# A change to a kernel

A Trainium2 kernel in raw Bass. Each change is traced through the code before it is run; then its result is given, and at the end why.

## The inputs

From the reference program:

~~~python
kernel_name = 'mk_adaln_attn_ffn_d2_seqx_r4_0f3c48'
~~~

The reference program's inputs, by name, type and shape:

~~~text
x: float32 [4, 512, 512]
fside_BxSxS_0: float32 [4, 512, 512]
cond_512: float32 [4, 128]
L0_cond_w: float32 [512]
L0_cond_u: float32 [512]
L0_attn_Wq: float32 [512, 512]
L0_attn_Wk: float32 [512, 512]
L0_attn_Wv: float32 [512, 512]
L0_attn_Wo: float32 [512, 512]
L0_attn_bo: float32 [512]
L0_cond2_w: float32 [512]
L0_cond2_u: float32 [512]
L0_ffn_rg_w: float32 [16, 512]
L0_ffn_ru_w: float32 [16, 512]
L0_ffn_extra_scale: float32 [16]
L0_ffn_extra_bias: float32 [16]
L0_ffn_Wg: float32 [16, 352, 512]
L0_ffn_Wu: float32 [16, 352, 512]
L0_ffn_Wd: float32 [16, 512, 352]
L0_ffn_Sg: float32 [704, 512]
L0_ffn_Su: float32 [704, 512]
L0_ffn_Sd: float32 [512, 704]
L1_cond_w: float32 [512]
L1_cond_u: float32 [512]
L1_attn_conv_w: float32 [512, 1, 4]
L1_attn_conv_b: float32 [512]
L1_attn_xproj_w: float32 [160, 512]
L1_attn_dtproj_w: float32 [512, 128]
L1_attn_dtproj_b: float32 [512]
L1_attn_A_log: float32 [512, 16]
L1_attn_D_skip: float32 [512]
L1_cond2_w: float32 [512]
L1_cond2_u: float32 [512]
L1_ffn_conv_w: float32 [512, 2]
L1_ffn_Wq: float32 [512, 256]
L1_ffn_Wk: float32 [512, 256]
L1_ffn_Wv: float32 [512, 512]
L1_ffn_Wg: float32 [512, 512]
L1_ffn_router_w: float32 [16, 32, 2]
L1_ffn_Wout: float32 [512, 512]
~~~

## The kernel

This version passes the check below. Parts that the changes do not touch are left out, as marked.

~~~python
from contextlib import ExitStack
import concourse.bass as bass
from concourse import mybir
F32 = mybir.dt.float32
I32 = mybir.dt.int32
U32 = mybir.dt.uint32
BF16 = mybir.dt.bfloat16
ALU = mybir.AluOpType
ACT = mybir.ActivationFunctionType
AX = mybir.AxisListType
ZERO = 1
P = 128
NB = 4
T = 512
C = 512
NC = C // P
NT = T // P
NK = NB * NC
NLAYER = 4
HEADS = 16
DH = C // HEADS
HG = P // DH
MASKED = -1.0e30
NS = 16
DTR = 128
EPS = 1e-5
E = 16
TOPK = 4
I = 352
# ... lines 30 to 32 left out
NBLK = NTOK * TOPK // P + E
# ... lines 34 to 40 left out
        self.eng, self.sem, self.base, self.n = eng, sem, 0, 0
# ... lines 42 to 45 left out
    def sync(self):
        self.eng.wait_ge(self.sem, ZERO + self.base + self.n)
    def enter(self, i, per_iteration):
        self.outer = (self.base, self.n, per_iteration)
        self.base, self.n = self.base + self.n + i * per_iteration, 0
    def leave(self, iterations):
        base, n, per = self.outer
        assert self.n == per, (self.n, per)
        self.base, self.n = base, n + per * iterations
def build(nc, io):
    ctx = ExitStack()
    with ctx:
        fresh = []
        def sem(name, stack=None):
            fresh.append((stack or ctx).enter_context(nc.semaphore(name)))
            return fresh[-1]
        def plain_sem(name):
            return ctx.enter_context(nc.semaphore(name))
# ... lines 64 to 70 left out
        def sb(name, shape, dt=F32, stack=None):
            return (stack or ctx).enter_context(nc.sbuf_tensor(name, shape, dt))
# ... lines 73 to 81 left out
        X = sb("X", [P, NK * T])
        ident = sb("ident", [P, P])
# ... lines 84 to 86 left out
        psum = [ctx.enter_context(nc.psum_tensor(f"bank{i}", [P, T], F32)) for i in range(8)]
        Xe = nc.dram_tensor("Xe_scratch", [NBLK * P, C], F32, kind="Internal").ap()
        Ye = nc.dram_tensor("Ye_scratch", [NBLK * P, C], F32, kind="Internal").ap()
        G_dram = nc.dram_tensor("G_scratch", [NLAYER * NK, P, T], F32, kind="Internal").ap()
# ... lines 91 to 120 left out
        def wkv_vector(dve, m, s, lk, own, euv_here=False):
# ... lines 122 to 263 left out
        attention(nc, io, {**locals(), "sem": stage_sem, "pair": lambda n: [stage_sem(n + "0"), stage_sem(n + "1")]})
# ... lines 265 to 269 left out
    sb, sem, pair, X, ident, psum, G_dram = (g[k] for k in ("sb", "sem", "pair", "X", "ident", "psum", "G_dram"))
# ... lines 271 to 287 left out
        gt = sb("gt", [P, NC * T], stack=st)
# ... lines 289 to 317 left out
        USES = 20 // 2
# ... lines 319 to 322 left out
                def load_g(k):
                    sp.dma_start(gt[:].rearrange("p (c t) -> p c t", c=NC),
                                 G_dram[k:k + NC].rearrange("c p t -> p c t")).then_inc(a_g, 16)
# ... lines 326 to 414 left out
                def row(b):
                    pe.wait_ge(a_r, ZERO + b + 1)
                    pe.wait_ge(a_w[0], ZERO + 16)
                    for tt in range(NT):
                        project(b, use_v[tt], lambda c: r[:, c, tt * P:tt * P + P], lambda c: wv[:, c, :])
                    for part in range(2):
                        pe.wait_ge(a_w[1 + part], ZERO + 16)
                        project_qk(b, 0, part)
                    for s in range(STEPS + 4):
                        if s < STEPS:
                            scores(b, s)
                        if 2 <= s < STEPS + 2:
                            transposes(b, s - 2)
                        if s >= 4:
                            context(b, s - 4)
                        if s % 16 == 7 and s > 16:
                            turn(b, s // 16 - 1)
                        if s % 16 in (8, 10) and s // 16 + 1 < NC:
                            project_qk(b, s // 16 + 1, s % 16 // 10)
                    turn(b, NC - 1)
                    use = use_t[NC - 1]
                    pe.wait_ge(a_pf[use % 2], ZERO + b * USES + use // 2 + 1)
                    pe.wait_ge(a_w[3], ZERO + 16)
                    for m in range(NC):
                        project(b, use_o[m], lambda c: wo[:, c, m * P:m * P + P], lambda c: cT[:, c, :])
# ... lines 440 to 444 left out
                def evict(b, use, out, scale=1.0):
                    act.wait_ge(a_pr[use % 2], ZERO + b * USES + use // 2 + 1)
                    act.activation(out, ps_p[use % 2][:], ACT.Copy, scale=scale).then_inc(a_pf[use % 2], 1)
# ... lines 448 to 459 left out
                def sigmoid(b):
                    act.activation(r[:].rearrange("p c t -> p (c t)"), X[:, bass.ds(b * NC * T, NC * T)], ACT.Sigmoid
                                   ).then_inc(a_sig, 1)
# ... lines 463 to 503 left out
                def gated(b):
                    dve.wait_ge(a_g, ZERO + b * 16 + 16)
                    dve.wait_ge(a_sig, ZERO + b + 1)
                    dve.tensor_tensor(r[:].rearrange("p c t -> p (c t)"), r[:].rearrange("p c t -> p (c t)"), gt[:],
                                      ALU.mult).then_inc(a_r, 1)
# ... lines 509 to 563 left out
def experts(nc, io, g):
    sb, sem, pair, X, ident, psum, G_dram = (g[k] for k in ("sb", "sem", "pair", "X", "ident", "psum", "G_dram"))
# ... lines 566 to 568 left out
    with ExitStack() as keep:
        endm = sb("endm", [P, E + WBUF], I32, stack=keep)
        slot = sb("slot", [P, NBLK], I32, stack=keep)
# ... lines 572 to 586 left out
        m_sc = g["plain_sem"]("m_sc")
# ... lines 588 to 591 left out
        b_w = g["plain_sem"]("b_w")
        g["start"]()
        with ExitStack() as st:
# ... lines 595 to 606 left out
            before = sb("before", [P, P], stack=st)
# ... lines 608 to 623 left out
            with nc.Block() as block:
                @block.sync
                def _(sp):
                    def load_g(b):
                        sp.dma_start(R[:, b * NC:b * NC + NC, :],
                                     G_dram[NK + b * NC:NK + b * NC + NC].rearrange("c p t -> p c t")
                                     ).then_inc(m_g[b], 16)
# ... lines 631 to 756 left out
                def _(dve):
# ... lines 758 to 770 left out
                    def add_shared(b):
                        for c in range(NC):
# ... lines 773 to 775 left out
                            dve.tensor_tensor(xk, xk, ps_y[p][:], ALU.add).then_inc(s_yf[p], 1)
# ... lines 777 to 801 left out
                    dve.tensor_scalar(flat["M"], flat["rank"], TOPK - 0.5, None, ALU.is_lt).then_inc(m_M, 1)
# ... lines 803 to 849 left out
        GW, DW = NC * I, len(IJ) * C
        UN = 4
        with ExitStack() as st:
# ... lines 853 to 862 left out
            ps_x, ps_g, ps_u, ps_h, ps_y = psum[0:2], psum[2:4], psum[4:6], psum[6], psum[7]
# ... lines 864 to 866 left out
            with nc.Block() as block:
                @block.sync
                def _(sp):
                    def load(n, m, p):
                        sp.wait_ge(b_tx[p], ZERO + m)
                        sp.dma_start(xg[p][:], Xe[bass.ds(n * P, P)]).then_inc(b_x[p], 16)
                    def store(n, p):
                        sp.wait_ge(b_ye, ZERO + n + 1)
                        sp.dma_start(Ye[bass.ds(n * P, P)], ys[p][:]).then_inc(b_st[p], 16)
# ... lines 876 to 902 left out
                    for p in range(2):
                        sp.wait_ge(b_st[p], ZERO + 16 * NBLK // 2)
                        sp.wait_ge(g["wk_store"][p], ZERO + 16 * 2 * NK)
                @block.gpsimd
                def _(pool):
                    def load(e, s, first=False):
                        if not first:
                            done = pool.value_load(endm[0:1, bass.ds(e, 1)], min_val=0, max_val=NBLK)
                            pool.wait_ge(b_y, ZERO + done)
# ... lines 912 to 930 left out
                def _(pe):
                    def turn_x(n, m, p):
                        pe.wait_ge(b_x[p], ZERO + m * 16 + 16)
                        pe.wait_ge(b_xt[p], ZERO + m)
                        for c in range(NC):
                            mm = pe.transpose(ps_x[p][:, c * P:c * P + P], xg[p][:, c * P:c * P + P], ident[:])
                        mm.then_inc(b_tx[p], 1)
                    def gate(n, m, p, par):
                        pe.wait_ge(b_xt[p], ZERO + m + 1)
                        pe.wait_ge(b_h[p], ZERO + m)
                        for c in range(NC):
                            mm = pe.matmul(ps_g[p][:, 0:I], xgT[p][:, c, :], wg[:, bass.ds(par * GW + c * I, I)],
                                           start=c == 0, stop=c == NC - 1)
                        mm.then_inc(b_gate[p], 1)
                    def up(n, m, p, par):
                        for c in range(NC):
                            mm = pe.matmul(ps_u[p][:, 0:I], xgT[p][:, c, :], wu[:, bass.ds(par * GW + c * I, I)],
                                           start=c == 0, stop=c == NC - 1)
                        mm.then_inc(b_gu[p], 1)
                    def turn_h(n, m, p):
                        pe.wait_ge(b_h[p], ZERO + m + 1)
                        pe.wait_ge(b_hte, ZERO + n)
                        for j, (at, w) in enumerate(IJ):
                            mm = pe.transpose(ps_h[0:w, j * P:j * P + P], h[p][:, at:at + w], ident[:])
                        mm.then_inc(b_ht, 1)
                    def down(n, m, p, par):
                        pe.wait_ge(b_hte, ZERO + n + 1)
                        pe.wait_ge(b_ye, ZERO + n)
                        for j, (at, w) in enumerate(IJ):
                            mm = pe.matmul(ps_y[:], hT[p][0:w, j, :], wd[0:w, bass.ds(par * DW + j * C, C)],
                                           start=j == 0, stop=j == len(IJ) - 1)
                        mm.then_inc(b_y, 1)
                    def slot_of(n):
                        return pe.value_load(slot[0:1, bass.ds(n, 1)], min_val=0, max_val=WBUF - 1)
                    def body(i, first=False, last=False):
                        par = None if first else slot_of(i * UN - 1)
                        for q in range(UN):
                            n, m, p = i * UN + q, i * 2 + q // 2, q % 2
                            before = (n - 1, m - 1 + p, 1 - p, par)
# ... lines 970 to 976 left out
                            if q < UN - 1 or not last:
                                turn_x(n + 1, m + p, 1 - p)
                            if q or not first:
                                down(*before)
                    turn_x(0, 0, 0)
                    body(0, first=True)
                    with pe.Fori(1, NBLK // UN - 1) as i:
                        body(i)
                    body(NBLK // UN - 1, last=True)
# ... lines 986 to 988 left out
                def _(act):
                    def evict_x(n, m, p):
                        act.wait_ge(b_tx[p], ZERO + m + 1)
                        act.activation(xgT[p][:].rearrange("p c t -> p (c t)"), ps_x[p][:], ACT.Copy
                                       ).then_inc(b_xt[p], 1)
                    def evict_y(n, m, p):
                        act.wait_ge(b_y, ZERO + n + 1)
                        act.wait_ge(b_st[p], ZERO + m * 16)
                        act.activation(ys[p][:], ps_y[:], ACT.Copy).then_inc(b_ye, 1)
                    def body(i, tiles, first=False, last=False):
                        for q in range(UN):
# ... lines 1000 to 1002 left out
                            if q < UN - 1 or not last:
# ... lines 1004 to 1010 left out
                    with act.Fori(1, WITH) as i:
                        body(i, True)
                    with act.Fori(WITH, NBLK // UN - 1) as i:
                        body(i, False)
                    body(NBLK // UN - 1, False, last=True)
                    evict_y(NBLK - 1, NBLK // 2 - 1, 1)
                @block.vector
                def _(dve):
# ... lines 1019 to 1038 left out
                            dve.wait_ge(b_gu[p], ZERO + m + 1)
                            dve.tensor_tensor(h[p][:], sl[p][:], ps_u[p][:, 0:I], ALU.mult).then_inc(b_h[p], 1)
                            if tiles:
                                for _ in range(5):
                                    next(tile)
                    body(0, True, first=True)
                    for start, stop, tiles in ((1, WITH, True), (WITH, NBLK // UN - 1, False)):
                        with dve.Fori(start, stop) as i:
                            own.enter(i - start, UN + (2 * (g["WKV_OWN"] + 1) if tiles else 0))
                            body(i, tiles)
                            own.leave(stop - start)
                    body(NBLK // UN - 1, False)
                    evict_h(NBLK - 1, NBLK // 2 - 1, 1)
# ... lines 1052 to 1142 stand in the diff
                        pool.wait_ge(d_done[p], ZERO + t // NT)
                    for k in range(TOPK):
                        pool.indirect_dma_start(
# ... lines 1146 to 1163 stand in the diff
                    b, tt = t // NT, t % NT
                    pe.wait_ge(d_y[tt], 16 * TOPK * (b + 1))
                    pe.wait_ge(d_dg[tt], ZERO + TOPK * (b + 1))
                    if tt == 0 and b:
                        pe.wait_ge(d_x, ZERO + b * NC)
                    for c in range(NC):
                        for k in range(TOPK):
# ... lines 1171 to 1381 stand in the diff
                        dve.wait_ge(d_done[p], ZERO + b)
                    for k in range(TOPK):
# ... lines 1384 to 1401 stand in the diff
    L = NB
    DK = C // 2
    HK, HV = DK // HEADS, C // HEADS
    f_in, f_g, f_sig, f_r, f_cv, f_xs, f_own, f_o, f_std, f_sc, f_d, f_st, f_var, f_out = (
        sem(n) for n in ("f_in", "f_g", "f_sig", "f_r", "f_cv", "f_xs", "f_own", "f_o", "f_std", "f_sc", "f_d",
                         "f_st", "f_var", "f_out"))
    f_p, f_pf = ([sem(f"{n}{j}") for j in range(4)] for n in ("f_p", "f_pf"))
    f_wt = [sem(f"f_wt{j}") for j in range(4)]
    f_t, f_te, f_w = (pair(n) for n in ("f_t", "f_te", "f_w"))
    g["start"]()
    with ExitStack() as st:
        wqk, wv, wg, wo = (sb(f"f_w{n}", [P, NC, C], stack=st) for n in ("qk", "v", "g", "o"))
        gt = sb("f_gt", [P, NK, P], stack=st)
        r = sb("f_rt", [P, NK, P], stack=st)
        cv = sb("f_conv", [P, NK, P], stack=st)
        xs = sb("f_xst", [P, NK, P], stack=st)
# ... lines 1418 to 1426 left out
        xo = sb("f_xo", [P, NK, P], stack=st)
        cs = sb("f_cs", [P, 2, L, HK // 2], stack=st)
        taps = sb("f_taps", [P, NC, 2], stack=st)
# ... lines 1430 to 1436 left out
        ps_p, ps_t, ps_w = psum[0:4], psum[4:6], psum[6:8]
        JT = T // P
        with nc.Block() as block:
            @block.sync
            def _(sp):
                sp.dma_start(taps[:], io["ftaps"]).then_inc(f_in, 16)
                sp.dma_start(cs[:].rearrange("p a l d -> p (a l d)"), io["cs"].to_broadcast([P, 2 * L * HK // 2])
                             ).then_inc(f_in, 16)
                sp.dma_start(rr[:].rearrange("p a c -> p (a c)"), io["fr"].to_broadcast([P, 2 * C])).then_inc(f_in, 16)
                def load(t):
                    if t:
                        sp.wait_ge(f_r, ZERO + t)
                    sp.dma_start(gt[:], G_dram[3 * NK:4 * NK].rearrange("k p t -> p k t")[:, :, t * P:t * P + P]
                                 ).then_inc(f_g, 16)
                load(0)
                for i, (w, n) in enumerate(((wqk, "Wqk"), (wv, "fWv"), (wg, "fWg"), (wo, "fWout"))):
                    sp.dma_start(w[:], io[n].rearrange("(c p) n -> p c n", p=P)).then_inc(f_wt[i], 16)
                load(1)
                for t in range(JT):
# ... lines 1456 to 1458 left out
                    sp.dma_start(io["out"].rearrange("k p t -> p k t")[:, :, t * P:t * P + P], xo[:]
# ... lines 1460 to 1462 left out
            def _(pe):
                def project(t):
                    pe.wait_ge(f_xs, ZERO + t + 1)
                    for l in range(L):
                        for j, w in enumerate((wqk, wv, wg)):
# ... lines 1468 to 1472 left out
                            for c in range(NC):
                                mm = pe.matmul(ps_p[use % 4][:], xs[:, l * NC + c, :], w[:, c, :],
                                               start=c == 0, stop=c == NC - 1)
                            mm.then_inc(f_p[use % 4], 1)
                def output(t):
                    pe.wait_ge(f_o, ZERO + t + 1)
                    for l in range(L):
                        if t or l >= 2:
                            pe.wait_ge(f_te[l % 2], ZERO + t * 2 + l // 2)
                        for c in range(NC):
                            mm = pe.transpose(ps_t[l % 2][:, c * P:c * P + P], o[:, l, c * P:c * P + P], ident[:])
                        mm.then_inc(f_t[l % 2], 1)
                    for p in range(2):
                        pe.wait_ge(f_te[p], ZERO + t * 2 + 2)
                    for m in range(NC):
                        if t or m >= 2:
                            pe.wait_ge(f_out, ZERO + t * NC + m - 1)
                        for c in range(NC):
                            mm = pe.matmul(ps_w[m % 2][:], wo[:, c, m * P:m * P + P], oT[:, c, :],
                                           start=c == 0, stop=c == NC - 1)
                        mm.then_inc(f_w[m % 2], 1)
# ... lines 1494 to 1500 left out
            def _(act):
                def sigmoid(t):
                    if t:
                        act.wait_ge(f_cv, ZERO + t * 2 * NC)
                    act.activation(r[:], X[:].rearrange("p (k t) -> p k t", k=NK)[:, :, t * P:t * P + P], ACT.Sigmoid
                                   ).then_inc(f_sig, 1)
# ... lines 1507 to 1509 left out
                def evict(t, use):
                    l, j = use // 3, use % 3
                    act.wait_ge(f_p[use % 4], ZERO + t * 3 + use // 4 + 1)
                    if use == 0 and t >= 2:
                        act.wait_ge(f_o, ZERO + t - 1)
                    ps = ps_p[use % 4]
                    if j == 0:
                        act.activation(qk[t % 2][:, l, 0:DK], ps[:, 0:DK], ACT.Silu)
                        ins = act.activation(qk[t % 2][:, l, DK:], ps[:, DK:], ACT.Copy)
                    elif j == 1:
                        ins = act.activation(v[t % 2][:, l, :], ps[:], ACT.Copy)
                    else:
                        ins = act.activation(gate[t % 2][:, l, :], ps[:], ACT.Silu)
                    ins.then_inc(f_pf[use % 4], 1)
# ... lines 1524 to 1529 left out
                for t in range(JT):
                    for use in range(3 * L):
# ... lines 1532 to 1535 left out
                        if use == 5:
                            act.wait_ge(f_d, ZERO + t * 2 + 1)
                            act.activation(tiny["sc_"][:], tiny["ad"][:], ACT.Sigmoid).then_inc(f_sc, 1)
# ... lines 1539 to 1547 left out
                    for l in range(L):
                        act.wait_ge(f_t[l % 2], ZERO + t * 2 + l // 2 + 1)
                        act.activation(oT[:, :, l * P:l * P + P], ps_t[l % 2][:].rearrange("p (c t) -> p c t", c=NC),
                                       ACT.Copy).then_inc(f_te[l % 2], 1)
# ... lines 1552 to 1554 left out
            def _(dve):
# ... lines 1556 to 1564 left out
                def convolve(t):
                    dve.wait_ge(f_g, ZERO + t * 16 + 16)
                    dve.wait_ge(f_sig, ZERO + t + 1)
                    dve.tensor_tensor(r[:], r[:], gt[:], ALU.mult).then_inc(f_r, 1)
                    if t:
                        dve.wait_ge(f_xs, ZERO + t)
                    dve.wait_ge(f_r, ZERO + t + 1)
                    for c in range(NC):
                        dve.tensor_scalar(cv[:, c::NC, :], r[:, c::NC, :], taps[:, c, 1:2], None, ALU.mult
                                          ).then_inc(f_cv, 1)
                    dve.wait_ge(f_cv, ZERO + t * 2 * NC + NC)
                    for c in range(NC):
                        dve.scalar_tensor_tensor(cv[:, NC + c::NC, :], r[:, c:NK - NC:NC, :], taps[:, c, 0:1],
                                                 cv[:, NC + c::NC, :], ALU.mult, ALU.add).then_inc(f_cv, 1)
                def add(t, m):
                    dve.wait_ge(f_w[m % 2], ZERO + t * 2 + m // 2 + 1)
                    if m == 0 and t:
                        dve.wait_ge(f_st, ZERO + t * 16)
                    dve.tensor_tensor(xo[:, m::NC, :],
                                      X[:].rearrange("p (k t) -> p k t", k=NK)[:, m::NC, t * P:t * P + P],
                                      ps_w[m % 2][:].rearrange("p (l t) -> p l t", l=L), ALU.add).then_inc(f_out, 1)
# ... lines 1586 to 1706 left out
    io = {k: nc.dram_tensor("in_" + k, a.shape, mybir.dt.from_np(a.dtype), kind="ExternalInput").ap()
          for k, a in arrays.items()}
# ... lines 1709 to 1712 left out
~~~

## The check

Each version is built for the chip and then run in the instruction-level simulator with its race detector on. The run must end, and the outputs must be finite and agree with the reference within bounds. A version can fail by a data race, a semaphore race, a deadlock, NaN or inf, wrong values, a read of memory that it has not written, or a refusal by the build. The simulator fills memory that was never written with NaN and refuses most reads of bytes that still belong to an earlier tile.

## Change 1, to the kernel above

~~~diff
--- before.py
+++ after.py
@@ -1052,91 +1052,78 @@
                     g["own_after_blocks"] = own.n
 def state_space(nc, io, g):
     sb, sem, pair, X, ident, psum, G_dram = (g[k] for k in ("sb", "sem", "pair", "X", "ident", "psum", "G_dram"))
-    BC_dram = nc.dram_tensor("BC_scratch", [2 * NS, T], F32, kind="Internal").ap()
+    C_dram = nc.dram_tensor("C_scratch", [NS, T], F32, kind="Internal").ap()
     RING = 4
     TAPS = 4
-    ON_PE = 2
-    v_in, v_c, v_g, v_sig, v_r, v_u, v_x, v_dt, v_bc0, v_bcs0, v_bc, v_dl, v_abs, v_ln, v_du = (
-        sem(n) for n in ("v_in", "v_c", "v_g", "v_sig", "v_r", "v_u", "v_x", "v_dt", "v_bc0", "v_bcs0", "v_bc", "v_dl", "v_abs",
-                         "v_ln", "v_du"))
+    PAD = TAPS - 1
+    ALL = NB * NS
+    W_CONV, W_DT, W_DL, W_BC, USES = 0, NC, NC + 1, 2 * NC + 1, 2 * NC + 2
+    v_in, v_c, v_sig, v_r, v_u, v_x, v_bc, v_cst, v_du, v_dl, v_a, v_dg = (
+        sem(n) for n in ("v_in", "v_c", "v_sig", "v_r", "v_u", "v_x", "v_bc", "v_cst", "v_du", "v_dl", "v_a", "v_dg"))
+    v_g = [sem(f"v_g{b}") for b in range(NB)]
+    v_w, v_wf, v_soft, v_ln = (sem(n) for n in ("v_w", "v_wf", "v_soft", "v_ln"))
+    v_b, v_db = sem("v_b"), sem("v_db")
     v_ring = [sem(f"v_ring{j}") for j in range(RING)]
-    v_da, v_h, v_hc, v_y, v_out, v_a = (sem(n) for n in ("v_da", "v_h", "v_hc", "v_y", "v_out", "v_a"))
+    v_da, v_h, v_hc, v_y, v_out = (sem(n) for n in ("v_da", "v_h", "v_hc", "v_y", "v_out"))
     v_own = sem("v_own")
-    v_cv, v_uu, v_dg = (sem(n) for n in ("v_cv", "v_uu", "v_dg"))
-    v_bcs = g["plain_sem"]("v_bcs")
     d_dg, d_done = ([sem(f"{n}{j}") for j in range(NT)] for n in ("d_dg", "d_done"))
     d_y = [g["plain_sem"](f"d_y{j}") for j in range(NT)]
     d_x = sem("d_x")
     posk, wkk, Ye = g["posk"], g["wkk"], g["Ye"]
     g["start"]()
     with ExitStack() as st:
-        gt = sb("v_gt", [P, NC, T], stack=st)
+        R = sb("v_R", [P, NK, PAD + T], stack=st)
         sig = sb("v_sigx", [P, NC, T], stack=st)
-        r = sb("v_r", [P, NC, TAPS - 1 + T], stack=st)
         u = sb("v_u", [P, NC, T], stack=st)
         du = sb("v_dut", [P, NC, T], stack=st)
-        delta = sb("v_delta", [P, NC, T], stack=st)
-        soft = sb("v_soft", [P, NC, T], stack=st)
-        relu = sb("v_relu", [P, NC, T], stack=st)
+        delta = [sb(f"v_delta{j}", [P, NC, T], stack=st) for j in range(2)]
+        soft = [sb(f"v_soft{j}", [P, T], stack=st) for j in range(2)]
+        relu = [sb(f"v_relu{j}", [P, T], stack=st) for j in range(2)]
         dtT = sb("v_dtT", [P, T], stack=st)
-        bcT = sb("v_bcT", [2 * NS, T], stack=st)
-        ring = [sb(f"v_bc{j}", [P, 2, T], stack=st) for j in range(RING)]
-        dA, dBu, h, hC = ([sb(f"v_{n}{s}", [P, NC, T], stack=st) for s in range(2)] for n in ("dA", "dBu", "h", "hC"))
+        bcT = sb("v_bcT", [P, T], stack=st)
+        ring = [sb(f"v_c{j}", [P, T], stack=st) for j in range(RING)]
+        dA, h, hC = ([sb(f"v_{n}{s}", [P, NC, T], stack=st) for s in range(2)] for n in ("dA", "h", "hC"))
         xw = sb("v_xw", [P, NC, DTR + 2 * NS], stack=st)
         dw = sb("v_dw", [P, C], stack=st)
         taps = sb("v_taps", [P, NC, TAPS], stack=st)
         cvec = sb("v_cvec", [P, 3, NC], stack=st)
-        diag = sb("v_diag", [P, ON_PE, TAPS, P], stack=st)
+        diag = sb("v_diag", [P, NC, TAPS, P], stack=st)
         ddiag = sb("v_ddiag", [P, NC, P], stack=st)
         alog = sb("v_alog", [P, NC, NS], stack=st)
         aexp = sb("v_aexp", [P, NC, NS], stack=st)
         A = sb("v_A", [P, NC, NS], stack=st)
-        ps_y, ps_dt, ps_bc, ps_dl = psum[0:4], psum[4], psum[5], psum[6:8]
-        yk = [[a[:, k, :] for k in range(TOPK)] for a in (*h, *dBu)]
+        ps_y, ps_w, ps_b, ps_d = psum[0:4], psum[4], psum[5], psum[6:8]
+        yk = [[a[:, k, :] for k in range(TOPK)] for a in (*h, *hC)]
         dg = [[dA[j % 2][:, j // 2, k * P:(k + 1) * P] for k in range(TOPK)] for j in range(NT)]
         with nc.Block() as block:
             @block.sync
             def _(sp):
+                sp.dma_start(taps[:], io["taps"]).then_inc(v_in, 16)
+                sp.dma_start(cvec[:], io["cvec"]).then_inc(v_in, 16)
                 sp.dma_start(xw[:], io["xprojT"].rearrange("(c p) n -> p c n", p=P)).then_inc(v_in, 16)
                 sp.dma_start(dw[:], io["dtprojT"]).then_inc(v_in, 16)
-                sp.dma_start(taps[:], io["taps"]).then_inc(v_in, 16)
-                sp.dma_start(cvec[:], io["cvec"]).then_inc(v_in, 16)
                 sp.dma_start(alog[:], io["alog"]).then_inc(v_in, 16)
-                def load_g(b, first=False):
-                    if not first:
-                        sp.wait_ge(v_r, ZERO + b)
-                    sp.dma_start(gt[:], G_dram[bass.ds(b * NC + 2 * NK, NC)].rearrange("c p t -> p c t")
-                                 ).then_inc(v_g, 16)
-                def store_bc(b):
-                    sp.wait_ge(v_bc, ZERO + b * (NS // RING) * 16)
-                    for slot in v_ring:
-                        sp.wait_ge(slot, ZERO + b * (NS // RING) * 16)
-                    sp.dma_start(BC_dram, bcT[:]).then_inc(v_bcs, 16)
-                def row(after, first=False, last=False):
-                    if not last:
-                        load_g(after)
-                    b = after - 1
+                for b in range(NB):
+                    sp.dma_start(R[:, b * NC:b * NC + NC, PAD:],
+                                 G_dram[2 * NK + b * NC:2 * NK + b * NC + NC].rearrange("c p t -> p c t")
+                                 ).then_inc(v_g[b], 16)
+                for b in range(NB):
+                    sp.wait_ge(v_bc, ZERO + b + 1)
+                    if b:
+                        for slot in v_ring:
+                            sp.wait_ge(slot, ZERO + b * (NS // RING) * 16)
+                    sp.dma_start(C_dram, bcT[NS:2 * NS, :]).then_inc(v_cst, 16)
+                    sp.wait_ge(v_cst, ZERO + b * 16 + 16)
                     for n in range(NS):
-                        if n >= RING or not first:
-                            sp.wait_ge(v_hc, ZERO + b * NS + (n + 1 - RING))
-                        if n == 0 and not first:
-                            sp.wait_ge(v_bcs, b * 16)
-                        sp.dma_start(ring[n % RING][:],
-                                     BC_dram.rearrange("(a n) t -> n a t", a=2)[n:n + 1].to_broadcast([P, 2, T])
+                        m = b * NS + n
+                        if m >= RING:
+                            sp.wait_ge(v_hc, ZERO + m + 1 - RING)
+                        sp.dma_start(ring[n % RING][:], C_dram[n:n + 1].to_broadcast([P, T])
                                      ).then_inc(v_ring[n % RING], 16)
-                    if not last:
-                        store_bc(after)
-                load_g(0, first=True)
-                sp.wait_ge(v_bc0, ZERO + 1)
-                sp.dma_start(BC_dram, bcT[:]).then_inc(v_bcs0, 16)
-                sp.wait_ge(v_bcs0, ZERO + 16)
-                row(1, first=True)
-                with sp.Fori(2, NB) as after:
-                    row(after)
-                row(NB, last=True)
             @block.gpsimd
             def _(pool):
-                pool.memset(r[:, :, 0:TAPS - 1], 0.0).then_inc(v_c, 1)
+                pool.memset(R[:, :, 0:PAD], 0.0).then_inc(v_c, 1)
+                pool.memset(bcT[:], 0.0).then_inc(v_c, 1)
                 for t in range(TT):
                     p = t % NT
                     if t >= NT:
@@ -1146,18 +1133,14 @@
                             out=yk[p][k], out_offset=None, in_=Ye,
                             in_offset=bass.IndirectOffsetOnAxis(ap=posk[:, t, k:k + 1], axis=0),
                             bounds_check=NBLK * P - 1, oob_is_err=False).then_inc(d_y[p], 16)
-                def row(b, first=False):
-                    for n in range(NS):
-                        p = n % 2
-                        pool.wait_ge(v_ring[n % RING], ZERO + (b * (NS // RING) + n // RING) * 16 + 16)
-                        if n >= 2 or not first:
-                            pool.wait_ge(v_y, ZERO + b * NS + n - 1)
-                        pool.wait_ge(v_h, ZERO + b * NS + n + 1)
-                        pool.tensor_tensor(hC[p][:], h[p][:], ring[n % RING][:, 1:2, :].to_broadcast([P, NC, T]),
-                                           ALU.mult).then_inc(v_hc, 1)
-                row(0, first=True)
-                with pool.Fori(1, NB) as b:
-                    row(b)
+                for m in range(ALL):
+                    pool.wait_ge(v_ring[m % RING], ZERO + m // RING * 16 + 16)
+                    if m >= 2:
+                        pool.wait_ge(v_y, ZERO + m - 1)
+                    pool.wait_ge(v_h, ZERO + m + 1)
+                    pool.tensor_tensor(hC[m % 2][:], h[m % 2][:],
+                                       ring[m % RING][:].rearrange("p (o t) -> p o t", o=1).to_broadcast([P, NC, T]),
+                                       ALU.mult).then_inc(v_hc, 1)
             @block.tensor
             def _(pe):
                 def combine(t):
@@ -1171,211 +1154,220 @@
                             mm = pe.matmul(ps_y[c][:, tt * P:tt * P + P], yk[tt][k][:, c * P:c * P + P], dg[tt][k],
                                            start=k == 0, stop=k == TOPK - 1)
                     mm.then_inc(d_done[tt], 1)
-                def convolve(b, c, first=False):
-                    pe.wait_ge(v_r, ZERO + b + 1)
-                    if not first:
-                        pe.wait_ge(v_abs, ZERO + b * NC)
+                def before(b, use):
+                    pe.wait_ge(v_wf, ZERO + b * USES + use)
+                def convolve(b, c):
+                    before(b, W_CONV + c)
+                    if c == 0:
+                        pe.wait_ge(v_r, ZERO + b + 1)
                     for j in range(TAPS):
-                        mm = pe.matmul(ps_dl[c % 2][:], diag[:, c, j, :], r[:, c, j:j + T],
+                        mm = pe.matmul(ps_w[:], diag[:, c, j, :], R[:, b * NC + c, j:j + T],
                                        start=j == 0, stop=j == TAPS - 1)
-                    mm.then_inc(v_cv, 1)
-                def project_bc(b, first=False):
+                    mm.then_inc(v_w, 1)
+                def project_dt(b):
+                    before(b, W_DT)
                     pe.wait_ge(v_u, ZERO + b * NC + NC)
-                    if not first:
-                        pe.wait_ge(v_x, ZERO + b * 2)
                     for c in range(NC):
-                        pe.matmul(ps_bc[0:2 * NS, :], xw[:, c, DTR:], u[:, c, :], start=c == 0, stop=c == NC - 1)
-                def project_dt(b):
+                        mm = pe.matmul(ps_w[:], xw[:, c, 0:DTR], u[:, c, :], start=c == 0, stop=c == NC - 1)
+                    mm.then_inc(v_w, 1)
+                def delta_of(b, c):
+                    before(b, W_DL + c)
+                    pe.wait_ge(v_x, ZERO + b + 1)
+                    pe.matmul(ps_w[:], dw[:, c * P:c * P + P], dtT[:], start=True, stop=True).then_inc(v_w, 1)
+                def project_bc(b):
+                    before(b, W_BC)
                     for c in range(NC):
-                        mm = pe.matmul(ps_dt[:], xw[:, c, 0:DTR], u[:, c, :], start=c == 0, stop=c == NC - 1)
-                    mm.then_inc(v_dt, 1)
-                def delta_of(b, c):
-                    pe.wait_ge(v_x, ZERO + b * 2 + 2)
-                    if c >= 2:
-                        pe.wait_ge(v_abs, ZERO + b * NC + (c - 1))
-                    pe.matmul(ps_dl[c % 2][:], dw[:, c * P:c * P + P], dtT[:], start=True, stop=True
-                              ).then_inc(v_dl, 1)
-                def row(b, first=False, last=False):
-                    if first:
-                        pe.wait_ge(d_x, ZERO + NB * NC)
-                    else:
-                        pe.wait_ge(v_out, ZERO + b * NC)
-                    for c in range(NC):
-                        pe.matmul(ps_y[c][:], ddiag[:, c, :], u[:, c, :], start=True, stop=False,
-                                  skip_group_check=True)
+                        mm = pe.matmul(ps_w[0:2 * NS, :], xw[:, c, DTR:], u[:, c, :], start=c == 0, stop=c == NC - 1)
+                    mm.then_inc(v_w, 1)
+                def spread(m):
+                    pe.wait_ge(v_bc, ZERO + m // NS + 1)
+                    if m:
+                        pe.wait_ge(v_db, ZERO + m)
+                    n = m % NS
+                    pe.matmul(ps_b[:], ident[:, n:n + 1].to_broadcast([P, P]), bcT[:], start=True, stop=True
+                              ).then_inc(v_b, 1)
+                def row(b):
                     for n in range(NS):
-                        pe.wait_ge(v_hc, ZERO + b * NS + n + 1)
+                        m = b * NS + n
+                        if m + 2 < ALL:
+                            spread(m + 2)
+                        if n == 0:
+                            if b:
+                                pe.wait_ge(v_out, ZERO + b * NC)
+                            else:
+                                pe.wait_ge(d_x, ZERO + NB * NC)
+                            for c in range(NC):
+                                pe.matmul(ps_y[c][:], ddiag[:, c, :], u[:, c, :], start=True, stop=False,
+                                          skip_group_check=True)
+                        pe.wait_ge(v_hc, ZERO + m + 1)
                         for c in range(NC):
-                            mm = pe.matmul(ps_y[c][:], ident[:], hC[n % 2][:, c, :], start=False, stop=n == NS - 1,
+                            mm = pe.matmul(ps_y[c][:], ident[:], hC[m % 2][:, c, :], start=False, stop=n == NS - 1,
                                            skip_group_check=True)
                         mm.then_inc(v_y, 1)
-                        if not last:
-                            if n in (1, 3):
-                                convolve(b + 1, n // 2)
+                        if b + 1 < NB:
+                            if 1 <= n < 1 + NC:
+                                convolve(b + 1, n - 1)
                             elif n == 5:
+                                project_dt(b + 1)
+                            elif 6 <= n < 6 + NC:
+                                delta_of(b + 1, n - 6)
+                            elif n == 12:
                                 project_bc(b + 1)
-                            elif n == 6:
-                                project_dt(b + 1)
-                            elif n in (8, 9):
-                                for c in range(2):
-                                    delta_of(b + 1, (n - 8) * 2 + c)
                 pe.wait_ge(v_in, ZERO + 80)
-                pe.wait_ge(v_dg, ZERO + ON_PE * TAPS + NC)
+                pe.wait_ge(v_dg, ZERO + NC * TAPS + NC)
                 for t in range(TT):
                     combine(t)
-                    if t in (6, 7):
-                        convolve(0, t - 6, first=True)
-                    elif t == 8:
-                        project_bc(0, first=True)
-                    elif t == 9:
+                    if 9 <= t < 9 + NC:
+                        convolve(0, t - 9)
+                    elif t == 13:
                         project_dt(0)
-                    elif t in (10, 11):
-                        for c in range(2):
-                            delta_of(0, (t - 10) * 2 + c)
-                row(0, first=True)
-                with pe.Fori(1, NB - 1) as b:
+                for c in range(NC):
+                    delta_of(0, c)
+                pe.wait_ge(v_c, ZERO + 2)
+                project_bc(0)
+                spread(0)
+                spread(1)
+                for b in range(NB):
                     row(b)
-                row(NB - 1, last=True)
             @block.scalar
             def _(act):
-                soft_flat = soft[:].rearrange("p c t -> p (c t)")
                 def sigmoid(b):
-                    act.activation(sig[:].rearrange("p c t -> p (c t)"), X[:, bass.ds(b * NC * T, NC * T)], ACT.Sigmoid
+                    act.wait_ge(d_x, ZERO + b * NC + NC)
+                    if b:
+                        act.wait_ge(v_r, ZERO + b)
+                    act.activation(sig[:].rearrange("p c t -> p (c t)"), X[:, b * NC * T:(b + 1) * NC * T], ACT.Sigmoid
                                    ).then_inc(v_sig, 1)
                 def convolved(b, c):
-                    act.wait_ge(v_cv, ZERO + b * ON_PE + c + 1)
-                    if c == 0 and b is not 0:
-                        act.wait_ge(v_uu, ZERO + b)
-                    act.activation(u[:, c, :], ps_dl[c % 2][:], ACT.Identity, bias=cvec[:, 0, c:c + 1]).then_inc(v_u, 1)
-                def evict(b, first=False):
-                    act.wait_ge(v_dt, ZERO + b + 1)
-                    ins = act.activation(bcT[:], ps_bc[0:2 * NS, :], ACT.Copy)
-                    if first:
-                        ins.then_inc(v_bc0, 1)
-                    else:
-                        ins.then_inc(v_bc, NS // RING * 16)
-                    act.activation(dtT[:], ps_dt[:], ACT.Copy).then_inc(v_x, 2)
-                def absolute(b, c):
-                    act.wait_ge(v_dl, ZERO + b * NC + c + 1)
-                    act.activation(relu[:, c, :], ps_dl[c % 2][:], ACT.Relu, bias=cvec[:, 1, c:c + 1])
-                    act.activation(soft[:, c, :], ps_dl[c % 2][:], ACT.Abs, bias=cvec[:, 1, c:c + 1]).then_inc(v_abs, 1)
-                def softplus(b):
-                    act.wait_ge(v_abs, ZERO + b * NC + NC)
-                    act.activation(soft_flat, soft_flat, ACT.Exp, scale=-1.0).then_inc(v_ln, 1)
-                    act.wait_ge(v_ln, ZERO + b * 2 + 1)
-                    act.activation(soft_flat, soft_flat, ACT.Ln, bias=1.0).then_inc(v_ln, 1)
-                def row(b, first=False, last=False):
-                    act.wait_ge(v_du, ZERO + b + 1)
+                    act.wait_ge(v_w, ZERO + b * USES + W_CONV + c + 1)
+                    if c == 0 and b:
+                        act.wait_ge(v_du, ZERO + b)
+                    act.activation(u[:, c, :], ps_w[:], ACT.Identity, bias=cvec[:, 0, c:c + 1]).then_inc(v_u, 1)
+                    act.sem_inc(v_wf, 1)
+                def low_rank(b):
+                    act.wait_ge(v_w, ZERO + b * USES + W_DT + 1)
+                    act.activation(dtT[:], ps_w[:], ACT.Copy).then_inc(v_x, 1)
+                def softplus(b, c):
+                    i = b * NC + c
+                    act.wait_ge(v_w, ZERO + b * USES + W_DL + c + 1)
+                    if i >= 2:
+                        act.wait_ge(v_dl, ZERO + i - 1)
+                    act.activation(soft[c % 2][:], ps_w[:], ACT.Abs, bias=cvec[:, 1, c:c + 1]).then_inc(v_soft, 1)
+                    act.activation(relu[c % 2][:], ps_w[:], ACT.Relu, bias=cvec[:, 1, c:c + 1]).then_inc(v_soft, 1)
+                    act.wait_ge(v_soft, ZERO + i * 3 + 2)
+                    act.activation(soft[c % 2][:], soft[c % 2][:], ACT.Exp, scale=-1.0).then_inc(v_soft, 1)
+                    act.wait_ge(v_soft, ZERO + i * 3 + 3)
+                    act.activation(ps_w[:], soft[c % 2][:], ACT.Ln, bias=1.0).then_inc(v_ln, 1)
+                def input_output(b):
+                    act.wait_ge(v_w, ZERO + b * USES + W_BC + 1)
+                    if b:
+                        act.wait_ge(v_b, ZERO + b * NS)
+                        act.wait_ge(v_cst, ZERO + b * 16)
+                    act.activation(bcT[0:2 * NS, :], ps_w[0:2 * NS, :], ACT.Copy).then_inc(v_bc, 1)
+                def row(b):
+                    act.wait_ge(v_dl, ZERO + b * NC + NC)
                     for n in range(NS):
-                        if n >= 2 or not first:
-                            act.wait_ge(v_h, ZERO + b * NS + n - 1)
+                        m = b * NS + n
+                        if m >= 2:
+                            act.wait_ge(v_h, ZERO + m - 1)
                         for c in range(NC):
-                            ins = act.activation(dA[n % 2][:, c, :], delta[:, c, :], ACT.Exp, scale=A[:, c, n:n + 1])
+                            ins = act.activation(dA[m % 2][:, c, :], delta[b % 2][:, c, :], ACT.Exp,
+                                                 scale=A[:, c, n:n + 1])
                         ins.then_inc(v_da, 1)
-                        if not last:
-                            if n == 0:
-                                sigmoid(b + 1)
-                            elif n in (5, 6):
-                                convolved(b + 1, n - 5)
-                            elif n == 9:
-                                evict(b + 1)
-                            elif n in (11, 12):
-                                for c in range(2):
-                                    absolute(b + 1, (n - 11) * 2 + c)
-                            elif n == 13:
-                                softplus(b + 1)
-                act.wait_ge(d_x, ZERO + NC)
-                sigmoid(0)
+                        if b + 1 < NB:
+                            if 3 <= n < 3 + NC:
+                                convolved(b + 1, n - 3)
+                            elif n == 7:
+                                low_rank(b + 1)
+                            elif 8 <= n < 8 + NC:
+                                softplus(b + 1, n - 8)
+                            elif n == 15:
+                                input_output(b + 1)
                 act.wait_ge(v_in, ZERO + 80)
                 act.activation(aexp[:], alog[:], ACT.Exp).then_inc(v_a, 1)
                 act.wait_ge(v_a, ZERO + 1)
                 act.activation(A[:], aexp[:], ACT.Copy, scale=-1.0).then_inc(v_a, 1)
                 act.wait_ge(v_a, ZERO + 2)
-                for c in range(ON_PE):
+                for b in range(NB - 1):
+                    sigmoid(b)
+                for c in range(NC):
                     convolved(0, c)
-                evict(0, first=True)
+                low_rank(0)
+                sigmoid(NB - 1)
                 for c in range(NC):
-                    absolute(0, c)
-                softplus(0)
-                row(0, first=True)
-                with act.Fori(1, NB - 1) as b:
+                    softplus(0, c)
+                act.wait_ge(v_c, ZERO + 2)
+                input_output(0)
+                for b in range(NB):
                     row(b)
-                row(NB - 1, last=True)
             @block.vector
             def _(dve):
                 own = Steps(dve, v_own)
+                def row_of(b, c):
+                    return X[:, (b * NC + c) * T:(b * NC + c + 1) * T]
+                def add(b):
+                    for done in d_done:
+                        dve.wait_ge(done, ZERO + b + 1)
+                    for c in range(NC):
+                        dve.tensor_tensor(row_of(b, c), row_of(b, c), ps_y[c][:], ALU.add).then_inc(d_x, 1)
                 def gated(b):
-                    dve.wait_ge(v_g, ZERO + b * 16 + 16)
+                    x = R[:, b * NC:b * NC + NC, PAD:]
+                    dve.wait_ge(v_g[b], ZERO + 16)
                     dve.wait_ge(v_sig, ZERO + b + 1)
-                    dve.tensor_tensor(r[:, :, TAPS - 1:], sig[:], gt[:], ALU.mult).then_inc(v_r, 1)
-                def tap(b, j, first=False):
-                    if j == 0:
-                        dve.wait_ge(v_r, ZERO + b + 1)
-                        if not first:
-                            dve.wait_ge(v_y, ZERO + (b - 1) * NS + 1)
-                    own.sync()
-                    for c in range(ON_PE, NC):
-                        w, src = taps[:, c, j:j + 1], r[:, c, j:j + T]
-                        if j == 0:
-                            ins = dve.tensor_scalar(u[:, c, :], src, w, cvec[:, 0, c:c + 1], ALU.mult, ALU.add)
-                        else:
-                            ins = dve.scalar_tensor_tensor(u[:, c, :], src, w, u[:, c, :], ALU.mult, ALU.add)
-                        if j < TAPS - 1:
-                            own(ins)
-                        else:
-                            ins.then_inc(v_u, 1)
-                def row_of(b, c):
-                    return X[:, bass.ds((b * NC + c) * T, T)]
+                    dve.tensor_tensor(x, x, sig[:], ALU.mult).then_inc(v_r, 1)
+                def delta_of(b, c):
+                    dve.wait_ge(v_ln, ZERO + b * NC + c + 1)
+                    if c == 0 and b >= 2:
+                        dve.wait_ge(v_da, ZERO + (b - 1) * NS)
+                    dve.tensor_tensor(delta[b % 2][:, c, :], relu[c % 2][:], ps_w[:], ALU.add).then_inc(v_dl, 1)
+                    dve.sem_inc(v_wf, 1)
                 def take(b):
                     dve.wait_ge(v_y, ZERO + b * NS + NS)
                     for c in range(NC):
                         dve.tensor_tensor(row_of(b, c), row_of(b, c), ps_y[c][:], ALU.add).then_inc(v_out, 1)
-                def row(b, first=False, last=False):
-                    if not first:
-                        dve.wait_ge(v_da, ZERO + b * NS)
+                def scan(m, c):
+                    return dve.tensor_tensor_scan(h[m % 2][:, c, :], dA[m % 2][:, c, :], ps_d[c % 2][:], 0.0,
+                                                  ALU.mult, ALU.add)
+                def inject(m, c):
+                    return dve.tensor_tensor(ps_d[c % 2][:], du[:, c, :], ps_b[:], ALU.mult)
+                def row(b):
                     dve.wait_ge(v_u, ZERO + b * NC + NC)
-                    dve.wait_ge(v_ln, ZERO + b * 2 + 2)
-                    dve.tensor_tensor(delta[:], relu[:], soft[:], ALU.add).then_inc(v_du, 1)
+                    dve.wait_ge(v_dl, ZERO + b * NC + NC)
+                    own.sync()
+                    dve.tensor_tensor(du[:], delta[b % 2][:], u[:], ALU.mult).then_inc(v_du, 1)
                     dve.wait_ge(v_du, ZERO + b + 1)
-                    own.sync()
-                    dve.tensor_tensor(du[:], delta[:], u[:], ALU.mult).then_inc(v_uu, 1)
-                    dve.wait_ge(v_uu, ZERO + b + 1)
                     for n in range(NS):
-                        p = n % 2
+                        m = b * NS + n
+                        dve.wait_ge(v_b, ZERO + m + 1)
+                        if m:
+                            dve.wait_ge(v_h, ZERO + m)
+                        own(inject(m, 0))
+                        own(inject(m, 1))
+                        dve.wait_ge(v_da, ZERO + m + 1)
+                        if m >= 2:
+                            dve.wait_ge(v_hc, ZERO + m - 1)
                         own.sync()
-                        dve.wait_ge(v_ring[n % RING], ZERO + (b * (NS // RING) + n // RING) * 16 + 16)
-                        own(dve.tensor_tensor(dBu[p][:], du[:], ring[n % RING][:, 0:1, :].to_broadcast([P, NC, T]),
-                                              ALU.mult))
+                        own(scan(m, 0))
                         own.sync()
-                        dve.wait_ge(v_da, ZERO + b * NS + n + 1)
-                        if n >= 2 or not first:
-                            dve.wait_ge(v_hc, ZERO + b * NS + n - 1)
-                        for c in range(NC):
-                            ins = dve.tensor_tensor_scan(h[p][:, c, :], dA[p][:, c, :], dBu[p][:, c, :], 0.0,
-                                                         ALU.mult, ALU.add)
-                            if c < NC - 1:
-                                own(ins)
-                        ins.then_inc(v_h, 1)
-                        if n == 1 and not first:
+                        own(inject(m, 2))
+                        own(scan(m, 1))
+                        own.sync()
+                        inject(m, 3).then_inc(v_db, 1)
+                        own(scan(m, 2))
+                        dve.wait_ge(v_db, ZERO + m + 1)
+                        own.sync()
+                        scan(m, 3).then_inc(v_h, 1)
+                        if n == 1 and b:
                             take(b - 1)
-                        if not last:
-                            if n == 1:
-                                gated(b + 1)
-                            elif 2 <= n < 2 + TAPS:
-                                tap(b + 1, n - 2)
+                        if b + 1 < NB and 8 <= n < 8 + NC:
+                            delta_of(b + 1, n - 8)
                 dve.wait_ge(v_in, ZERO + 80)
                 dve.wait_ge(v_c, ZERO + 1)
-                for c in range(ON_PE):
+                for c in range(NC):
                     for j in range(TAPS):
                         dve.tensor_scalar(diag[:, c, j, :], ident[:], taps[:, c, j:j + 1], None, ALU.mult
                                           ).then_inc(v_dg, 1)
                 for c in range(NC):
                     dve.tensor_scalar(ddiag[:, c, :], ident[:], cvec[:, 2, c:c + 1], None, ALU.mult).then_inc(v_dg, 1)
-                def add(b):
-                    for done in d_done:
-                        dve.wait_ge(done, ZERO + b + 1)
-                    for c in range(NC):
-                        dve.tensor_tensor(row_of(b, c), row_of(b, c), ps_y[c][:], ALU.add).then_inc(d_x, 1)
                 for t in range(TT):
                     p, b = t % NT, t // NT
                     if b:
@@ -1384,18 +1376,15 @@
                         dve.tensor_scalar(dg[p][k], ident[:], wkk[:, t, k:k + 1], None, ALU.mult).then_inc(d_dg[p], 1)
                     if t % NT == NT - 1 and b:
                         add(b - 1)
-                    if t == 2 * NT - 1:
-                        gated(0)
-                        for j in range(TAPS):
-                            tap(0, j, first=True)
+                    if t % NT == 0 and b >= 2:
+                        gated(b - 2)
+                gated(NB - 2)
                 add(NB - 1)
-                row(0, first=True)
-                with dve.Fori(1, NB - 1) as b:
-                    own.enter(b - 1, NS * NC + (TAPS - 1) * (NC - ON_PE))
+                for c in range(NC):
+                    delta_of(0, c)
+                gated(NB - 1)
+                for b in range(NB):
                     row(b)
-                    own.leave(NB - 2)
-                row(NB - 1, last=True)
-                own.sync()
                 take(NB - 1)
 def linear_attention(nc, io, g):
     sb, sem, pair, X, ident, psum, G_dram = (g[k] for k in ("sb", "sem", "pair", "X", "ident", "psum", "G_dram"))
~~~

### Trace

1. Inventory, in diff order.
- Names: `BC_dram` becomes `C_dram`; `USES` = 10 with W_CONV 0, W_DT 4, W_DL 5, W_BC 9. New semaphores are `v_w`, `v_wf`, `v_soft`, `v_cst`, `v_b`, `v_db` and four `v_g`.
- SBUF: `R` replaces `gt` and `r`; `delta` doubles, `soft` and `relu` shrink, `dBu` goes, `ring` halves, `diag` covers all four channels. `yk` now uses `h` and `hC`.
- PSUM: `ps_w` is bank 4, `ps_b` bank 5, `ps_d` banks 6 and 7.
- sync: four G loads, then the C store and 16 broadcasts per row, unrolled.
- gpsimd: memsets of the `R` pads and `bcT`, gathers into `yk`, flat loop over `ALL` = 64.
- tensor: `before`, convolve, projections and `spread`; a new prologue interleaved with `combine`.
- scalar: sigmoids, `convolved`, `low_rank`, `softplus` through `ps_w`, `input_output`.
- vector: `gated`, `delta_of`, inject and scan through PSUM, new placement of `gated` and `add`.

2. Space. Old stage: eight 8 KiB class tiles 65584, `dtT` and `bcT` 4096, `ring` 16384, eight state tiles 65536, weights and vectors 4720, `diag` 4096, `ddiag` 2048, alog group 768; total 163232 B. New stage: `R` 16*515*4 = 32960, `sig`, `u`, `du` 24576, `delta` 16384, `soft` and `relu` 8192, `dtT` and `bcT` 4096, `ring` 8192, six state tiles 49152, 4720, `diag` 8192, 2048, 768; total 159280 B. The stage shrinks, so space closes.

3. Operands. `inject` reads `du` in SBUF and `ps_b` in PSUM, and the scan reads `dA` in SBUF and `ps_d` in PSUM. The Trainium skill's PSUM page allows VectorE one PSUM tensor input, so both are legal. The fp32 Ln output to `ps_w` is a 4-byte ScalarE write, also legal. `spread` has a broadcast identity column as stationary operand and gives row n of `bcT` on every partition. The rows of `bcT` from 32 up are zeroed by the pool's memset, and `wait_ge(v_c, ZERO + 2)` stands before the first `spread`. No NaN enters there.

4. Early loads. All five `v_in` loads are awaited together at 80 by PE, ACT and DVE, so their changed order does not matter. Each G load has its own `v_g[b]`, waited at `ZERO + 16`. Loads write columns from PAD on and the memset writes columns 0 to 2, so these are disjoint. The pads reach PE through DVE's `v_c` wait followed by `v_dg`.

5. Combine phase. TT is 16 for NB = 4 rows of NT = 4 tiles. `combine(t)` increments `d_done[tt]` at its end. PE at t=4 waits d_x >= ZERO + 4, which `add(0)` supplies at DVE's t=7; that needs only tiles 0 to 3. At t=8 PE waits ZERO + 8, from `add(1)` at DVE's t=11, which needs tiles 4 to 7. DVE's `dg` writes for t=8 to 11 wait `d_done` for tiles 4 to 7. The gathers for t=8 on follow the same `d_done`. Up to here the chain moves.

6. Does DVE's inserted `gated(0)` at t=8 block it? It waits `v_sig` >= ZERO + 1. ACT's `sigmoid(0)` waits d_x >= ZERO + 4, which `add(0)` gave at t=7. It closes, and `v_r` becomes ZERO + 1. `sigmoid(1)` waits d_x >= ZERO + 8 and v_r >= ZERO + 1; `add(1)` at t=11 gives the first. `gated(1)` follows at t=12.

7. PE's new insertions: `if 9 <= t < 9 + NC: convolve(0, t - 9)`. After `combine(9)` comes `convolve(0, 0)`: v_wf >= ZERO + 0 holds, v_r >= ZERO + 1 holds, and bank 4 is written with `v_w` at ZERO + 1. After `combine(10)` comes `convolve(0, 1)`, whose `before(0, 1)` waits v_wf >= ZERO + 1. Who gives that? Only `act.sem_inc(v_wf, 1)` in `convolved(0, 0)` can at this point; DVE's `sem_inc` sits in `delta_of`, after all adds.

8. When does ACT reach `convolved(0, 0)`? The code is `for b in range(NB - 1): sigmoid(b)` and only then the convolved loop. So `sigmoid(2)` comes first, and it waits d_x >= ZERO + 2*4 + 4 = ZERO + 12. `add(2)` supplies increments 9 to 12 at DVE's t=15. It first waits every `d_done` at ZERO + 3.

9. The third increment of `d_done[3]` comes from `combine(11)`. On PE, `combine(11)` stands behind `convolve(0, 1)`, which was inserted after `combine(10)`. So PE waits for ACT's `v_wf`, ACT waits for `add(2)` on DVE, and DVE waits for `combine(11)` on PE. DVE may stop even before `add(2)`: at t=15, p=3, the `dg` write waits d_done[3] >= ZERO + 3, the same missing increment. The cycle has no other supplier and holds on every schedule.

10. Would the initial values open it? `v_wf` and `d_done` are both created with `sem` and both waited relative to ZERO, as are the conditions that passed in step 5. `v_wf` is incremented nowhere else in the stage. The cycle stands.

11. A second count fails as well. By `before(0, W_DL)` PE needs ZERO + 5, but `low_rank` increments only `v_x`, leaving ZERO + 4 after four `convolved` calls. DVE's `delta_of` needs the matmul that PE is withholding. `input_output` lacks a `v_wf` increment too, so even past step 9 the stage would stop.

12. The form of `act.sem_inc` is also doubtful. The Trainium skill's PSUM page says that a sequencer-only increment can fire while the previous engine instruction is in flight. `convolve(0, 1)` could then overwrite `ps_w` under the activation's read. But that `sem_inc` lies behind `sigmoid(2)`, so it is never issued in this version; the possible race is later than the cycle. The same holds for `dve.sem_inc` in `delta_of`.

13. Remaining places. `scan` and `inject` order reuse of `ps_d` through `own.sync`, `v_db` and `v_h`. `take(b - 1)` waits for the row's last `v_y`. All this lies after the stop.

14. Weighing. The cycle of steps 7 to 9 is certain and is met before the missing increments of step 11 and before any access that step 12 doubts. The run is expected to stop in the combine phase of the state-space stage, with PE held at `convolve(0, 1)`, so the forecast is a deadlock.

Verdict before the run: it deadlocks (chance of passing: 2 in 100).

### Result

The version deadlocked.

~~~text
DeadlockException: Deadlock detected!
simulate(): machine quiescent with 25 timeline(s) still parked — deadlock:
  Core 0: ACT waits for DVE, DVE waits for PE, PE waits for ACT.
  The program has branches, so an instruction said to be still to come may never run.
  Core 0: ACT is stuck at I-9242 (EventSemaphore, just before kernel.py:1238): d_x (Sem243) is 9 and must be >= 13. DVE I-9895 (TensorTensor, kernel.py:1311) would add 1, but comes 6 instructions after I-9887, where DVE is stuck; 7 more instructions would add to it.
  Core 0: DVE is stuck at I-9887 (TensorScalarPtr, kernel.py:1376): d_done
~~~

## Trying a fix

Steps 7 to 9 found it: ACT's "d_x is 9 and must be >= 13" is `sigmoid(2)`'s ZERO + 12; I-9895 is likely in `add(2)`, DVE parks on `d_done`, and the message is cut there. Steps 11 and 12 name further `v_wf` faults, mended too.

~~~diff
--- before.py
+++ after.py
@@ -1062,5 +1062,5 @@
         sem(n) for n in ("v_in", "v_c", "v_sig", "v_r", "v_u", "v_x", "v_bc", "v_cst", "v_du", "v_dl", "v_a", "v_dg"))
     v_g = [sem(f"v_g{b}") for b in range(NB)]
-    v_w, v_wf, v_soft, v_ln = (sem(n) for n in ("v_w", "v_wf", "v_soft", "v_ln"))
+    v_w, v_soft, v_ln = (sem(n) for n in ("v_w", "v_soft", "v_ln"))
     v_b, v_db = sem("v_b"), sem("v_db")
     v_ring = [sem(f"v_ring{j}") for j in range(RING)]
@@ -1155,10 +1155,11 @@
                                            start=k == 0, stop=k == TOPK - 1)
                     mm.then_inc(d_done[tt], 1)
-                def before(b, use):
-                    pe.wait_ge(v_wf, ZERO + b * USES + use)
                 def convolve(b, c):
-                    before(b, W_CONV + c)
                     if c == 0:
                         pe.wait_ge(v_r, ZERO + b + 1)
+                        if b:
+                            pe.wait_ge(v_bc, ZERO + b)
+                    else:
+                        pe.wait_ge(v_u, ZERO + b * NC + c)
                     for j in range(TAPS):
                         mm = pe.matmul(ps_w[:], diag[:, c, j, :], R[:, b * NC + c, j:j + T],
@@ -1166,5 +1167,4 @@
                     mm.then_inc(v_w, 1)
                 def project_dt(b):
-                    before(b, W_DT)
                     pe.wait_ge(v_u, ZERO + b * NC + NC)
                     for c in range(NC):
@@ -1172,9 +1172,10 @@
                     mm.then_inc(v_w, 1)
                 def delta_of(b, c):
-                    before(b, W_DL + c)
+                    if c:
+                        pe.wait_ge(v_dl, ZERO + b * NC + c)
                     pe.wait_ge(v_x, ZERO + b + 1)
                     pe.matmul(ps_w[:], dw[:, c * P:c * P + P], dtT[:], start=True, stop=True).then_inc(v_w, 1)
                 def project_bc(b):
-                    before(b, W_BC)
+                    pe.wait_ge(v_dl, ZERO + b * NC + NC)
                     for c in range(NC):
                         mm = pe.matmul(ps_w[0:2 * NS, :], xw[:, c, DTR:], u[:, c, :], start=c == 0, stop=c == NC - 1)
@@ -1243,5 +1244,4 @@
                         act.wait_ge(v_du, ZERO + b)
                     act.activation(u[:, c, :], ps_w[:], ACT.Identity, bias=cvec[:, 0, c:c + 1]).then_inc(v_u, 1)
-                    act.sem_inc(v_wf, 1)
                 def low_rank(b):
                     act.wait_ge(v_w, ZERO + b * USES + W_DT + 1)
@@ -1288,10 +1288,11 @@
                 act.activation(A[:], aexp[:], ACT.Copy, scale=-1.0).then_inc(v_a, 1)
                 act.wait_ge(v_a, ZERO + 2)
-                for b in range(NB - 1):
+                for b in range(NB - 2):
                     sigmoid(b)
                 for c in range(NC):
                     convolved(0, c)
                 low_rank(0)
-                sigmoid(NB - 1)
+                for b in range(NB - 2, NB):
+                    sigmoid(b)
                 for c in range(NC):
                     softplus(0, c)
@@ -1320,5 +1321,4 @@
                         dve.wait_ge(v_da, ZERO + (b - 1) * NS)
                     dve.tensor_tensor(delta[b % 2][:, c, :], relu[c % 2][:], ps_w[:], ALU.add).then_inc(v_dl, 1)
-                    dve.sem_inc(v_wf, 1)
                 def take(b):
                     dve.wait_ge(v_y, ZERO + b * NS + NS)
~~~

ACT now needs only `add(1)` before `convolved(0, 0)`, and that add needs only combines up to 7, so PE reaches `combine(11)`. Each reuse of `ps_w` waits for the increment on its last reader: `v_u`, `v_x`, `v_dl` or `v_bc`. Recounted through row 1's start, these waits close, and one semaphore goes. The risk is a later fault in the rows, such as a refused operand form or a race, that the deadlock hid. Chance of passing: 77 in 100.

The patched version passed the check.

The pass shows that the waits now close in the simulator; the patched version was not run on a chip. The order and the `v_wf` hunks ran together, so neither is proven alone. The patch cures the cycle but gives up the early `sigmoid(2)`: it now follows `low_rank(0)`, and `gated(NB - 2)` holds `add(NB - 1)` behind it. The `v_bc` wait in `convolve` adds no order, since `spread` has already waited for that count.

## Why change 1 failed

Each queue issues its waits in order, as the printed code does, so every wait ahead of a supplier must close without the step that is being held. Before the change `sigmoid(0)` was the only sigmoid that ACT ran ahead of row 0's `convolved`, and the two early `convolve` calls wrote separate banks without waiting for ACT to read either bank. A chip would hang too, since the cycle lies in the program's own waits and has no other supplier.

The trace in hindsight. The forecast was right, and steps 7 to 9 decided it. Step 9 rightly placed the t=15 `dg` write ahead of `add(2)`. Step 11's missing counts and step 12's doubt about `sem_inc` were never run by themselves: the failing run stopped before them, and the patched version neither waits for nor increments `v_wf`. It waits on `v_u`, `v_x`, `v_dl` and `v_bc`, which the instructions that read `ps_w` themselves increment. The results settle neither point. For the cycle, the value of `TT`, which step 5 gives as 16, and the semaphores' start at ZERO rest on lines that are left out; the message's `d_x` of 9 agrees with a start at ZERO and the eight increments of `add(0)` and `add(1)`.

To carry over. When a wait is inserted ahead of other work on a queue, as between the steps of a running loop, follow it to its supplier, list every wait that the supplier's queue issues before it, and follow those in turn. If one of them can be met only by work queued behind the inserted wait, the engines deadlock.
